# A change to a kernel

A Trainium2 kernel in Tile. Each change is traced through the code before it is run; then its result is given, and at the end why.

## The inputs

From the reference program:

~~~python
kernel_name = 'mk_xattn_ffn_d1_seqx_r4_6fd75a'
~~~

The reference program's inputs, by name, type and shape:

~~~text
x: float32 [1, 2048, 256]
ctx_1024: float32 [1, 1601, 256]
mask_BxS2_bk0: bool [1, 1601]
L0_xattn_ln_x_g: float32 [256]
L0_xattn_ln_x_b: float32 [256]
L0_xattn_ln_l_g: float32 [256]
L0_xattn_ln_l_b: float32 [256]
L0_xattn_q_gamma: float32 [64]
L0_xattn_k_gamma: float32 [64]
L0_xattn_W_q: float32 [256, 256]
L0_xattn_W_kv: float32 [256, 512]
L0_xattn_W_out: float32 [256, 256]
L0_xattn_b_out: float32 [256]
L0_ffn_w1: float32 [1024, 256]
L0_ffn_conv_w: float32 [1024, 1, 3]
L0_ffn_conv_b: float32 [1024]
L0_ffn_w2: float32 [256, 1024]
~~~

## The kernel

This version passes the check below. Parts that the changes do not touch are left out, as marked.

~~~python
import math
from contextlib import ExitStack
import concourse.bass as bass
import concourse.tile as tile
from concourse import mybir
from concourse.bass import ts
from concourse.masks import make_identity
from concourse._compat import with_exitstack
F32 = mybir.dt.float32
BF16 = mybir.dt.bfloat16
I32 = mybir.dt.int32
U8 = mybir.dt.uint8
AF = mybir.ActivationFunctionType
ALU = mybir.AluOpType
AX = mybir.AxisListType
PSUM = bass.MemoryType.PSUM
P = 128
FMAX = 3.4028234663852886e38
MAGIC = 12582912.0
LN_EPS = 1e-5
LAG = 30.0
RMS_EPS = 1e-8
QUANT_EPS = 1e-5
# ... lines 24 to 46 left out
):
    nc = tc.nc
    _, NL, D = x.shape
    NX = latent_ctx.shape[1]
    DH = q_gamma.shape[0]
    H = D // DH
    NPAIR = H * DH // P
    ND = D // P
    HID = w1.shape[0]
    NH = HID // P
    NQB = NL // P
    G = 256
    QPG = G // P
    NG = NL // G
    QW = 512
    NU = NL // QW
    NSUB = QW // P
    assert QW == 512 and NSUB * D == NPAIR * QW
    assert D == 256 and NPAIR == 2 and NL % 512 == 0
    x_t = x.rearrange("o (n p) d -> p (o n) d", p=P)
    out_t = out.rearrange("o (n p) d -> p (o n) d", p=P)
    NCB = (NX + P - 1) // P
    NLB = NL // P
    NKB = NCB + NLB
    NK = NKB * P
    const = ctx.enter_context(tc.tile_pool(name="const", bufs=1))
    sm = ctx.enter_context(tc.tile_pool(name="sm", bufs=4))
    ident = const.tile([P, P], F32, name="ident")
    make_identity(nc, ident)
    ident16 = const.tile([P, P], BF16, name="ident16")
    nc.vector.tensor_copy(ident16, ident)
    ones = const.tile([P, P], F32, name="ones")
    nc.gpsimd.memset(ones, 1.0)
    ones16 = const.tile([P, P], BF16, name="ones16")
    nc.vector.memset(ones16, 1.0)
    neg_half = const.tile([P, 2 * H], F32, name="neg_half")
    nc.gpsimd.memset(neg_half, -0.5)
    def inverse_root(x, floor, op, rows, shape, gpsimd=nc.gpsimd):
        gpsimd.tensor_scalar(x, x, floor, None, op)
        e = neg_half[:rows, : shape[-1]] if len(shape) == 1 else neg_half[
            :rows, : shape[0] * shape[1]
        ].rearrange("p (a b) -> p a b", a=shape[0])
        gpsimd.tensor_tensor(x, x, e, ALU.pow)
    wo_sb = const.tile([P, ND, D], F32, name="wo_sb")
    bo_sb = const.tile([P, D], F32, name="bo_sb")
    w1T = const.tile([P, ND, HID], BF16, name="w1T")
    w2T = const.tile([P, NH, D], BF16, name="w2T")
    cw_sb = const.tile([P, NH, 3], F32, name="cw_sb")
    cb_sb = const.tile([P, NH], F32, name="cb_sb")
    w_mean = const.tile([P, 2], F32, name="w_mean")
    maskc = const.tile([P, NCB], F32, name="maskc")
    OFF = 16
    xq_all = const.tile([P, ND, NL + 2 * OFF], BF16, name="xq_all")
    units1 = const.tile([P, NQB], F32, name="units1")
    for edge in (OFF - 1, OFF + NL):
        nc.gpsimd.memset(xq_all[:, :, edge : edge + 1], 0.0)
    q_un = [const.tile([P, NPAIR * QW], F32, name=f"q_un{g}") for g in range(NU)]
    qT = [t.rearrange("p (j q) -> p j q", j=NPAIR) for t in q_un]
    x1 = [q_un[qb // NSUB].rearrange("p (s d) -> p s d", d=D)[:, qb % NSUB, :] for qb in range(NQB)]
    NC = QW // 32
    sel = const.tile([P, NC], F32, name="sel")
# ... lines 108 to 110 left out
    second = const.tile([P, 1], F32, name="second")
    nc.vector.memset(second, 0.0)
    for base in (32, 96):
        nc.vector.memset(second[base : base + 32, :], -1.0)
    att = ExitStack()
    keys = att.enter_context(tc.tile_pool(name="keys", bufs=1))
    kT = keys.tile([P, NPAIR, NK], F32, name="kT")
    v_sb = keys.tile([P, NKB, D], F32, name="v_sb")
    if NX % P:
        nc.gpsimd.memset(kT[:, :, NX : NCB * P], 0.0)
        nc.gpsimd.memset(v_sb[:, NCB - 1, :], 0.0)
    mxp = att.enter_context(tc.tile_pool(name="mxp", bufs=2))
    ps_1 = ctx.enter_context(tc.tile_pool(name="ps_1", bufs=1, space=PSUM))
    ps_b = att.enter_context(tc.tile_pool(name="ps_b", bufs=3, space=PSUM))
    ps_o = att.enter_context(tc.tile_pool(name="ps_o", bufs=1, space=PSUM))
    def big(name):
        return ps_b.tile([P, 2, 512], F32, tag="big", name=name)
    def bank(name, shape, dtype=F32):
        return ps_1.tile(shape, dtype, tag="bank", name=name)
    def halves(hh):
        return slice(hh * DH, (hh + 1) * DH)
    class InOrder:
        def __init__(self, engine):
            self.engine = engine
        def __getattr__(self, name):
            def call(*args, **kwargs):
                return tc.keep_in_program_order(getattr(self.engine, name)(*args, **kwargs))
            return call
    tensor, vector = InOrder(nc.tensor), InOrder(nc.vector)
    scalar, gpsimd = InOrder(nc.scalar), InOrder(nc.gpsimd)
    units = [(g, pr) for g in range(NU) for pr in range(NPAIR)]
    looked = [NCB] if behind is not None else [*range(NCB, NKB), *range(NCB)]
    NLK = len(looked)
    mxs = {}
    if behind is not None:
        lag = const.tile([P, len(units) * NKB], F32, name="lag")
    def raw_scores(u, j, st, start=True, tensor=tensor):
        g, pr = units[u]
        for hh in range(2):
            tensor.matmul(
                st[:, hh, :], kT[halves(hh), pr, ts(j, P)], qT[g][halves(hh), pr, :],
                start=start, stop=True,
            )
    def look(u, n, free=False):
        j = looked[n]
        if n == 0:
            mxs[u] = mxp.tile([P, 2, NC, NLK], F32, tag="mxs", name="mxs")
        st = big("sa")
        raw_scores(u, j, st, tensor=nc.tensor if free else tensor)
        if j < NCB:
            sg = mxp.tile([P, 2, QW], F32, tag="sg", name="sg")
# ... lines 162 to 170 left out
    def column_maxima(u, vector=vector):
        m1 = sm.tile([P, 2 * NC], F32, tag="m1", name="m1", bufs=2)
        vector.tensor_reduce(
            m1, mxs.pop(u).rearrange("p h c j -> p (h c) j"), AX.X, ALU.max
        )
        m4 = sm.tile([P, 4, 2 * NC], F32, tag="m4", name="m4", bufs=2)
        vector.tensor_copy(m4, m1.unsqueeze(1).to_broadcast([P, 4, 2 * NC]))
        return m4
    def transpose_maxima(m4, tensor=tensor):
        tp = bank("tpm", [P, 2, P])
        tensor.transpose(tp[:, 0, :], m4.rearrange("p a b -> p (a b)"), ident)
        return tp
    def row_maxima(tp, vector=vector):
        nm = sm.tile([P, 32], F32, tag="nm", name="nm", bufs=2)
        hi = sm.tile([P, 32], BF16, tag="hi", name="hi", bufs=2)
        for dst in (hi, nm):
            vector.tensor_reduce(
                dst, tp[:, 0, :].rearrange("p (a i) -> p i a", a=4), AX.X, ALU.max,
                negate=True,
            )
        return tp, nm, hi
    def place_maxima(u, tp, nm, hi, vector=vector):
        val = tp[:, 1, :32]
        vector.scalar_tensor_tensor(val, hi, second, nm, ALU.mult, ALU.add)
        rows = sm.tile([P, NC, 32], BF16, tag="rows", name="rows", bufs=2)
        vector.tensor_tensor(
            rows, val.unsqueeze(1).to_broadcast([P, NC, 32]),
            sel.unsqueeze(2).to_broadcast([P, NC, 32]), ALU.mult,
        )
        shifts[u] = rows.rearrange("p c i -> p (c i)")
    with tc.tile_pool(name="pro", bufs=1, side="right") as pro, tc.tile_pool(
        name="pw", bufs=2, side="right"
    ) as pw:
# ... lines 204 to 210 left out
        def load(i):
            latent, t0, nb, rows = groups[i]
            t = pw.tile([P, 4, D], F32, tag="tok", name="tok", bufs=8)
            if latent:
                nc.sync.dma_start(t, x_t[:, t0 // P : t0 // P + 4, :])
            else:
                nc.sync.dma_start(
                    t[:rows, :nb, :],
                    latent_ctx[0, t0 : t0 + nb * rows, :].rearrange("(b p) d -> p b d", p=rows),
                )
            toks[i] = t
        load(0)
        load(1)
        def column(name, src):
            t = pro.tile([P, ND], F32, name=name)
            nc.scalar.dma_start(t, src.rearrange("(c p) -> p c", p=P))
            return t
        def head_column(name, src):
            t = pro.tile([P, 1], F32, name=name)
            for i in range(P // DH):
                nc.scalar.dma_start(t[i * DH : (i + 1) * DH, :], src.rearrange("(d o) -> d o", o=1))
            return t
        lg, lb = column("lg", ln_l_g), column("lb", ln_l_b)
        wkv_sb = pro.tile([P, ND, 2 * D], F32, name="wkv_sb")
        nc.scalar.dma_start(wkv_sb, w_kv.rearrange("(c p) o -> p c o", p=P))
        wq_sb = pro.tile([P, ND, D], F32, name="wq_sb")
# ... lines 237 to 239 left out
        mask8c = pro.tile([P, NCB], U8, name="mask8c")
# ... lines 241 to 251 left out
        def normalize(i):
            latent, _, nb, rows = groups[i]
            t = toks[i]
            st = pw.tile([P, 4, 6], F32, tag="st", name="st")
            mv = pw.tile([P, 4, 2], F32, tag="mv", name="mv")
            rs = pw.tile([P, 4], F32, tag="rs", name="rs")
# ... lines 258 to 273 left out
        def to_features(i):
# ... lines 275 to 278 left out
            feats[i] = pw.tile([P, ND, 512], F32, tag="feat", name="feat")
# ... lines 280 to 291 left out
        def head_norm(src, nb, rows, gamma, dst, then):
            raw = pw.tile([P, 2, D], F32, tag="raw", name="raw", bufs=4)
            sq = pw.tile([P, 2, D], F32, tag="sq", name="sq")
            ss = pw.tile([P, 2, H], F32, tag="ss", name="ss", bufs=4)
# ... lines 296 to 303 left out
            def finish():
                nn = pw.tile([P, 2, D], F32, tag="nn", name="nn")
# ... lines 306 to 310 left out
                tp = ps_o.tile([P, NPAIR, 2 * P], F32, tag="ot", name="tph")
# ... lines 312 to 320 left out
        def project_kv(j, nb, rows, feat, c0):
# ... lines 322 to 332 left out
            )
        def project_q(qb, feat, c0):
            qp = bank("qp", [P, 2, D])
            for b in range(2):
                for c in range(ND):
                    nc.tensor.matmul(
                        qp[:, b, :], feat[:, c, c0 + b * P : c0 + (b + 1) * P], wq_sb[:, c, :],
                        start=(c == 0), stop=(c == ND - 1),
                    )
            g, s = divmod(qb, NSUB)
            head_norm(qp, 2, P, qg, qT[g][:, :, s * P : (s + 2) * P], lambda: None)
        def parts(i):
            latent, t0, nb, rows = groups[i]
            feat = feats.pop(i)
            if latent:
                for b in range(0, nb, 2):
                    yield lambda b=b: project_q(t0 // P + b, feat, b * P)
            for b in range(0, nb, 2):
                n = min(2, nb - b)
                j = t0 // P + b + (NCB if latent else 0)
                yield lambda j=j, n=n, b=b: project_kv(j, n, rows, feat, b * P)
        w_parts = [[], []]
        def fetch_weights():
            for i, w in enumerate((w1, w2)):
                src = w.rearrange("(k a p) d -> p k a d", p=P, k=2)
                for k in range(2):
                    t = pro.tile([P, 4 * D], F32, name=f"w_sb{i}{k}")
                    nc.sync.dma_start(t.rearrange("p (a d) -> p a d", d=w.shape[1]), src[:, k])
                    w_parts[i].append(t)
        def weight_steps(i):
            part = pro.tile([P, 2], F32, name=f"part{i}")
            wr = pro.tile([P, 1], F32, name=f"wr{i}")
            wi = pro.tile([P, NH * D], BF16, name=f"wi{i}")
# ... lines 366 to 390 left out
        def first_maxima():
            for n in range(NLK):
                look(0, n, free=True)
            mx = transpose_maxima(column_maxima(0, nc.vector), nc.tensor)
            place_maxima(0, *row_maxima(mx, nc.vector), nc.vector)
# ... lines 396 to 401 left out
        for i in range(len(groups)):
# ... lines 403 to 406 left out
            for n, part in enumerate(parts(i)):
# ... lines 408 to 414 left out
                if len(later) > 2:
                    later.pop(0)()
            if i == 1 and NLK == 1:
                first_maxima()
        while later:
            later.pop(0)()
        for step in weight_work:
            next(step)
        if NLK > 1:
            first_maxima()
    plan = {}
    FRONT, MID, END = range(3)
    def at(k, call, when):
        plan.setdefault((k, when), []).append(call)
    def quant_scales(amax, n, vector=nc.vector):
        vector.tensor_scalar(amax, amax, QUANT_EPS, None, ALU.max)
        sc = sm.tile([P, QPG], F32, tag="qsc", name="qsc")
        vector.reciprocal(sc[:, :n], amax)
        vector.tensor_scalar(sc[:, :n], sc[:, :n], 127.0, None, ALU.mult)
        return sc
    def product_units(amax, i):
        vector.tensor_scalar(amax, amax, w_mean[:, i : i + 1], 1.0 / 127.0, ALU.mult, ALU.mult)
    def as_rows(cols, n):
        cm = sm.tile([P, QPG, P], F32, tag="cm", name="cm", bufs=2)
        for i in range(n):
            gpsimd.tensor_scalar(cm[:, i, :], ones, cols[:, i : i + 1], None, ALU.mult)
        return cm
    def repeat_rows(tp, cm):
        for i in range(QPG):
            tensor.transpose(tp[:, i, :], cm[:, i, :], ident)
    wk = ctx.enter_context(tc.tile_pool(name="wk", bufs=1, side="right"))
    ptp = ctx.enter_context(tc.tile_pool(name="ptp", bufs=8, side="right"))
    acp = ctx.enter_context(tc.tile_pool(name="acp", bufs=2, side="right"))
    with att:
        def scores(u, j):
            st = big("st")
            rows = shifts[u]
            for hh in range(2):
                tensor.matmul(
                    st[:, hh, :], ones16[halves(hh), :], rows[halves(hh), :],
                    start=True, stop=False,
                )
            raw_scores(u, j, st, start=False)
            return st
        def exponential(u, j, st):
            pt = ptp.tile([P, 2, QW], F32, tag="pt", name="pt")
            i = u * NKB + j
            scalar.activation(
                pt, st, AF.Exp, bias=maskc[:, j : j + 1] if j < NCB else 0.0,
                accum_out=None if behind is None else lag[:, i : i + 1],
            )
            return pt
        def attend(u, j, pt, ot, first, last):
            g, pr = units[u]
            for hh in range(2):
                h = 2 * pr + hh
                tensor.matmul(
                    ot[halves(hh), :], v_sb[:, j, h * DH : (h + 1) * DH], pt[:, hh, :],
                    start=first, stop=last,
                )
        def add_dma(dst, src, first=False):
            if first:
                gpsimd.dma_start(dst, src)
            else:
                gpsimd.dma_start(dst, src, accum_op=ALU.add)
        def add_up(k, b, n, pt, sums):
            acc, acd, acp_ = sums
            if n == 0 or n == 2:
                add_dma(sums[(b + n // 2) % 2], pt, b < 2)
            elif b == 0:
                gpsimd.tensor_copy(acp_, pt)
            else:
                gpsimd.tensor_tensor(acp_, acp_, pt, ALU.add)
        def finish_unit(k, sums, dst):
            box = {}
            acc, acd, acp_ = sums
            def denominators():
                box["dn"] = bank("dn", [P, QW])
                for hh in range(2):
                    tensor.matmul(
                        box["dn"][halves(hh), :], ones[:, :DH], acc[:, hh, :],
                        start=True, stop=True,
                    )
            def divide():
                vector.reciprocal(box["dn"], box["dn"])
                vector.tensor_tensor(dst, dst, box["dn"], ALU.mult)
            at(k + 1, lambda: add_dma(acd, acp_), FRONT)
            at(k + 3, lambda: add_dma(acc, acd), FRONT)
            at(k + 5, denominators, MID)
            at(k + 5, divide, END)
        def finish_block(k, qb, oT, sub):
            box = {}
            def project_out():
                box["po"] = bank("po", [P, D])
                for c in range(ND):
                    tensor.matmul(
                        box["po"], oT[:, c, ts(sub, P)], wo_sb[:, c, :],
                        start=(c == 0), stop=(c == ND - 1),
                    )
            def residual():
                vector.tensor_tensor(x1[qb], box["po"], x1[qb], ALU.add)
                st = sm.tile([P, 6], F32, tag="st3", name="st3")
                box["mv"] = sm.tile([P, 2], F32, tag="mv3", name="mv3")
                vector.bn_stats(st, x1[qb])
                vector.bn_aggr(box["mv"], st)
            def inverse_deviation():
                inverse_root(box["mv"][:, 1:2], LN_EPS, ALU.add, P, (1,), gpsimd)
            def normalize():
                box["y"] = wk.tile([P, D], F32, tag="y", name="y")
                vector.tensor_scalar(
                    box["y"], x1[qb], box["mv"][:, 0:1], box["mv"][:, 1:2], ALU.subtract, ALU.mult
                )
                vector.tensor_reduce(
                    units1[:, qb : qb + 1], box["y"], AX.X, ALU.max, apply_absolute_value=True
                )
                box["sc"] = quant_scales(units1[:, qb : qb + 1], 1, vector)
            def quantize():
                vector.tensor_scalar(box["y"], box["y"], box["sc"][:, 0:1], None, ALU.mult)
                box["yq"] = wk.tile([P, D], BF16, tag="yq", name="yq", bufs=2)
                vector.tensor_scalar(box["yq"], box["y"], MAGIC, -MAGIC, ALU.add, ALU.add)
            def transpose():
                t0 = OFF + qb * P
                for c in range(ND):
                    tc.keep_in_program_order(nc.sync.dma_start(
                        xq_all[:, c, t0 : t0 + P], box["yq"][:, ts(c, P)], transpose=True
                    ))
            def bias():
                gpsimd.tensor_tensor(x1[qb], x1[qb], bo_sb, ALU.add)
            for n, call in (
                (-1, bias), (0, project_out), (0, residual), (1, inverse_deviation), (2, normalize),
                (2, quantize), (2, transpose),
            ):
                at(k + n, call, MID if call is project_out else END)
        assert NKB == 29 and NCB == 13
        beats = [[NCB + i, i] for i in range(NCB)] + [list(range(2 * NCB, NKB))]
        NB = len(beats)
        AHEAD = NCB - 3 if NLK > 1 else 1
        pts = {}
        def unit_beat(k):
            u, b = divmod(k, NB)
            return (u, b, beats[b]) if u < len(units) else (u, b, [])
        for j in beats[0]:
            pts[0, j] = exponential(0, j, scores(0, j))
        oT = mx = ot = sums = None
        for k in range(len(units) * NB):
            u, b, blocks = unit_beat(k)
            v, _, following = unit_beat(k + 1)
            g, pr = units[u]
            ahead = u + 1 < len(units)
            if b == 0:
                if pr == 0:
                    oT = wk.tile([P, NPAIR, QW], F32, tag="oT", name="oT", bufs=2)
                ot = ps_o.tile([P, QW], F32, tag="ot", name="ot")
                sums = [
                    acp.tile([P, 2, QW], F32, tag=t, name=t) for t in ("acc", "acd", "acp")
                ]
            for call in plan.pop((k, FRONT), []):
                call()
            for n, j in enumerate(blocks):
                add_up(k, b, n, pts[u, j], sums)
            for j in following:
                pts[v, j] = exponential(v, j, scores(v, j))
            if ahead:
                for n in range(NLK):
                    if n * AHEAD // NLK == b:
                        look(u + 1, n)
                if b == AHEAD:
                    mx = column_maxima(u + 1)
            for call in plan.pop((k, MID), []):
                call()
            for n, j in enumerate(blocks):
                attend(u, j, pts.pop((u, j)), ot, (b, n) == (0, 0), (b, n) == (NB - 1, 2))
            if b == NB - 1:
                vector.tensor_copy(oT[:, pr, :], ot)
            for call in plan.pop((k, END), []):
                call()
            if ahead and b == AHEAD + 1:
                mx = transpose_maxima(mx)
            if ahead and b == AHEAD + 2:
                place_maxima(u + 1, *row_maxima(mx))
            if b == NB - 1:
                finish_unit(k + 1, sums, oT[:, pr, :])
                if pr == NPAIR - 1:
                    nc.sync.dma_start(
                        q_un[g].rearrange("p (s d) -> p s d", d=D), x_t[:, ts(g, NSUB), :]
                    )
                    for sub in range(NSUB):
                        finish_block(k + 8 + 2 * sub, g * NSUB + sub, oT, sub)
    fp = ctx.enter_context(tc.tile_pool(name="fp", bufs=2))
    ps_h = ctx.enter_context(tc.tile_pool(name="ps_h", bufs=2, space=PSUM))
    ps_f = ctx.enter_context(tc.tile_pool(name="ps_f", bufs=2, space=PSUM))
    ps_y = ctx.enter_context(tc.tile_pool(name="ps_y", bufs=1, space=PSUM))
    ib_all = fp.tile([P, NL + 2], F32, name="ib_all", bufs=1)
    for edge in (0, NL + 1):
        nc.gpsimd.memset(ib_all[:, edge : edge + 1], 0.0)
    NP = NH // 2
    groups_ = [{} for _ in range(NG)]
    chunk = {}
    def small(name):
        return ps_f.tile([P, QPG, P], F32, tag="small", name=name)
    def unit_rows(g):
        cols = units1[:, g * QPG : (g + 1) * QPG]
        product_units(cols, 0)
        groups_[g]["cm"] = as_rows(cols, QPG)
    def unit_spread(g):
        tb = small("tpu")
        repeat_rows(tb, groups_[g].pop("cm"))
        scalar.copy(ib_all[:, 1 + g * G : 1 + (g + 1) * G], tb.rearrange("p i t -> p (i t)"))
    def hidden(s):
        g, c = s // NP, s % NP * 2
        ph = ps_h.tile([P, 2, 512], F32, tag="ph", name="ph")
        for j in range(2):
            for k in range(ND):
                tensor.matmul(
                    ph[:, j, : G + 2], w1T[:, k, ts(c + j, P)],
                    xq_all[:, k, OFF - 1 + g * G : OFF + 1 + g * G + G], start=(k == 0), stop=(k == ND - 1),
                )
        chunk[s] = {"ph": ph}
    def dequantize(s):
        t0 = s // NP * G
        h = fp.tile([P, 2, G + 2], F32, tag="h", name="h", bufs=3)
        vector.tensor_tensor(
            h, chunk[s].pop("ph")[:, :, : G + 2],
            ib_all[:, t0 : t0 + G + 2].unsqueeze(1).to_broadcast([P, 2, G + 2]), ALU.mult,
        )
        chunk[s]["h"] = h
    def taps(s):
        c = s % NP * 2
        h = chunk[s]["h"]
        pre = fp.tile([P, 2, G], F32, tag="pre", name="pre", bufs=3)
        side = fp.tile([P, 3, G], F32, tag="side", name="side", bufs=2)
        for j in range(2):
            scalar.activation(
                pre[:, j, :], h[:, j, 1 : G + 1], AF.Identity,
                bias=cb_sb[:, c + j : c + j + 1], scale=cw_sb[:, c + j, 1:2],
            )
            scalar.activation(side[:, j, :], h[:, j, 0:G], AF.Copy, scale=cw_sb[:, c + j, 0:1])
        scalar.activation(side[:, 2, :], h[:, 1, 2 : G + 2], AF.Copy, scale=cw_sb[:, c + 1, 2:3])
        chunk[s].update(pre=pre, side=side)
    def last_tap(s):
        c = s % NP * 2
        h, pre, side = chunk[s]["h"], chunk[s]["pre"], chunk[s]["side"]
        gpsimd.tensor_tensor(side[:, 1, :], side[:, 1, :], side[:, 2, :], ALU.add)
        vector.scalar_tensor_tensor(
            pre[:, 0, :], h[:, 0, 2 : G + 2], cw_sb[:, c, 2:3], pre[:, 0, :], ALU.mult, ALU.add
        )
        gpsimd.tensor_tensor(pre, pre, side[:, 0:2, :], ALU.add)
    def silu(s):
        g, c = s // NP, s % NP * 2
        if c == 0:
            groups_[g]["t"] = fp.tile([P, G, NH], F32, tag="t", name="t", bufs=3)
        t = groups_[g]["t"][:, :, c : c + 2]
        scalar.activation(t.rearrange("p t c -> p c t"), chunk.pop(s)["pre"], AF.Silu)
    def magnitudes(g):
        b = groups_[g]
        b["m"] = fp.tile([P, G], F32, tag="m", name="m")
        vector.tensor_reduce(b["m"], b["t"], AX.X, ALU.max, apply_absolute_value=True)
    def columns(g):
        b = groups_[g]
        b["tp"] = small("tpa")
        for i in range(QPG):
            tensor.transpose(b["tp"][:, i, :], b["m"][:, ts(i, P)], ident)
    def scales(g):
        b = groups_[g]
        b["unit"] = sm.tile([P, QPG], F32, tag="am2", name="am2")
        vector.tensor_reduce(b["unit"], b.pop("tp"), AX.X, ALU.max)
        sc = quant_scales(b["unit"], QPG, vector)
        b["cm"] = as_rows(sc, QPG)
        product_units(b["unit"], 1)
    def scales_spread(g):
        b = groups_[g]
        b["tb"] = small("tpb")
        repeat_rows(b["tb"], b.pop("cm"))
    def rounding(g, i):
        b = groups_[g]
        part = b["t"][:, ts(i, P), :]
        vector.tensor_tensor(
            part, part, b["tb"][:, i, :].unsqueeze(2).to_broadcast([P, P, NH]), ALU.mult
        )
        if i == 0:
            b["hq"] = fp.tile([P, G, NH], BF16, tag="hq", name="hq")
        vector.tensor_scalar(b["hq"][:, ts(i, P), :], part, MAGIC, -MAGIC, ALU.add, ALU.add)
    def product(g):
        b = groups_[g]
        b["py"] = ps_y.tile([P, QPG, D], F32, tag="py", name="py")
        for i in range(QPG):
            for c in range(NH):
                tensor.matmul(
                    b["py"][:, i, :], b["hq"][:, ts(i, P), c], w2T[:, c, :],
                    start=(c == 0), stop=(c == NH - 1),
                )
    def residual_out(g):
        b = groups_[g]
        for i in range(QPG):
            qb = g * QPG + i
            res = fp.tile([P, D], F32, tag="res", name="res", bufs=3)
            vector.scalar_tensor_tensor(
                res, b["py"][:, i, :], b["unit"][:, i : i + 1], x1[qb], ALU.mult, ALU.add
            )
            nc.sync.dma_start(out_t[:, qb, :], res)
    later_pieces = {
        6: (magnitudes,), 7: (columns, scales),
        8: (scales_spread, lambda g: rounding(g, 0)), 9: (lambda g: rounding(g, 1),),
        10: (product,), 11: (residual_out,),
    }
    last = NG * NP
    def slot(s):
        if s == 0:
            unit_spread(0)
            unit_spread(1)
            hidden(0)
        if 0 <= s - 2 < last:
            silu(s - 2)
        if s < last:
            dequantize(s)
            taps(s)
        if s % NP == 3 and s // NP + 2 < NG:
            unit_rows(s // NP + 2)
        if 0 <= s - 1 < last:
            last_tap(s - 1)
        for g in range(NG):
            for call in later_pieces.get(s - g * NP, ()):
                call(g)
            if g > 1 and s == (g - 2) * NP + 3:
                unit_spread(g)
        if s + 1 < last:
            hidden(s + 1)
    unit_rows(0)
    unit_rows(1)
    for s in range(last + NP + 4):
        for when in (FRONT, MID):
            for call in plan.pop((len(units) * NB + s, when), []):
                call()
        slot(s)
        for call in plan.pop((len(units) * NB + s, END), []):
            call()
    assert not plan
    if behind is not None:
        worst = sm.tile([P, 1], F32, tag="worst", name="worst")
        nc.vector.tensor_reduce(worst, lag, AX.X, ALU.max)
        nc.vector.tensor_scalar(worst, worst, math.exp(LAG), None, ALU.is_gt)
        many = ps_f.tile([P, QPG, P], F32, tag="small", name="many")
        nc.tensor.matmul(many[:, 0, 0:1], ones, worst, start=True, stop=True)
        nc.vector.tensor_copy(behind, many[:, 0, 0:1])
@with_exitstack
def kernel_body(ctx: ExitStack, tc: tile.TileContext, *args: bass.AP):
    flags = ctx.enter_context(tc.tile_pool(name="flags", bufs=1))
    behind = flags.tile([P, 1], I32, name="behind")
    layer(tc, *args, behind)
    count = tc.nc.values_load(behind[0:1, 0:1], min_val=0, max_val=P)
    with tc.If(count > 0):
        layer(tc, *args, None)
_INS = [
    'x', 'ctx_1024', 'mask_BxS2_bk0',
# ... lines 769 to 772 left out
_OUTS = [((1, 2048, 256), 'float32')]
def kernel(**inputs):
# ... lines 775 to 781 left out
    for name in _INS:
        a = _np.ascontiguousarray(inputs[name])
        arrays[f"in_{name}_dram"] = a
        args.append(nc.dram_tensor(f"in_{name}_dram", a.shape, _mybir.dt.from_np(a.dtype), kind="ExternalInput").ap())
    for i, (shape, dtype) in enumerate(_OUTS):
        dt = _mybir.dt.from_np(_np.dtype(dtype))
        args.append(nc.dram_tensor(f"out_{i}_dram", shape, dt, kind="ExternalOutput").ap())
# ... lines 789 to 794 left out
~~~

## The check

Each version is built for the chip and then run in the instruction-level simulator with its race detector on. The run must end, and the outputs must be finite and agree with the reference within bounds. A version can fail by a data race, a semaphore race, a deadlock, NaN or inf, wrong values, a read of memory that it has not written, or a refusal by the build. The simulator fills memory that was never written with NaN and refuses most reads of bytes that still belong to an earlier tile. Tile gives a tile its slot at its first write; tiles of one tag take their slots in the order in which the code first writes them, while other ready work may be reordered; a deadlock over slots is found when the kernel is built. The race detector takes semaphore waits and drains, with what follows from them, as order. Queue order serves between TensorE's matmuls and transposes, except in the row-tile case below; on another engine it does not order a compute instruction's write after an earlier compute instruction's read, whatever the distance. It also counts as data races, when nothing orders them, two engines on one PSUM bank and 32-partition quadrant, reads included; two matmuls from different row tiles of one tiling mode into one bank and quadrant; and two Pool instructions in which different Q7 cores both read or both write the same 16 partitions, the cores being counted from each operand's start partition. A wait on an engine's compute instruction covers its earlier compute instructions. Most reads of SBUF or PSUM bytes last written under another tensor's name are refused, padding included.

## Change 1, to the kernel above

~~~diff
--- before.py
+++ after.py
@@ -73,8 +73,6 @@
     sm = ctx.enter_context(tc.tile_pool(name="sm", bufs=4))
     ident = const.tile([P, P], F32, name="ident")
     make_identity(nc, ident)
-    ident16 = const.tile([P, P], BF16, name="ident16")
-    nc.vector.tensor_copy(ident16, ident)
     ones = const.tile([P, P], F32, name="ones")
     nc.gpsimd.memset(ones, 1.0)
     ones16 = const.tile([P, P], BF16, name="ones16")
@@ -119,7 +117,7 @@
     if NX % P:
         nc.gpsimd.memset(kT[:, :, NX : NCB * P], 0.0)
         nc.gpsimd.memset(v_sb[:, NCB - 1, :], 0.0)
-    mxp = att.enter_context(tc.tile_pool(name="mxp", bufs=2))
+    mxp = att.enter_context(tc.tile_pool(name="mxp", bufs=1 if behind is None else 2))
     ps_1 = ctx.enter_context(tc.tile_pool(name="ps_1", bufs=1, space=PSUM))
     ps_b = att.enter_context(tc.tile_pool(name="ps_b", bufs=3, space=PSUM))
     ps_o = att.enter_context(tc.tile_pool(name="ps_o", bufs=1, space=PSUM))
@@ -423,7 +421,7 @@
         if NLK > 1:
             first_maxima()
     plan = {}
-    FRONT, MID, END = range(3)
+    FRONT, MID, END, LATE = range(4)
     def at(k, call, when):
         plan.setdefault((k, when), []).append(call)
     def quant_scales(amax, n, vector=nc.vector):
@@ -443,7 +441,9 @@
         for i in range(QPG):
             tensor.transpose(tp[:, i, :], cm[:, i, :], ident)
     wk = ctx.enter_context(tc.tile_pool(name="wk", bufs=1, side="right"))
-    ptp = ctx.enter_context(tc.tile_pool(name="ptp", bufs=8, side="right"))
+    ptp = ctx.enter_context(
+        tc.tile_pool(name="ptp", bufs=4 if behind is None else 6, side="right")
+    )
     acp = ctx.enter_context(tc.tile_pool(name="acp", bufs=2, side="right"))
     with att:
         def scores(u, j):
@@ -477,31 +477,34 @@
                 gpsimd.dma_start(dst, src)
             else:
                 gpsimd.dma_start(dst, src, accum_op=ALU.add)
-        def add_up(k, b, n, pt, sums):
-            acc, acd, acp_ = sums
-            if n == 0 or n == 2:
+        def add_up(b, n, pt, sums):
+            if n != 1:
                 add_dma(sums[(b + n // 2) % 2], pt, b < 2)
-            elif b == 0:
-                gpsimd.tensor_copy(acp_, pt)
+        def add_up_vector(b, pt, sums):
+            if b == 0:
+                vector.tensor_copy(sums[2], pt)
             else:
-                gpsimd.tensor_tensor(acp_, acp_, pt, ALU.add)
-        def finish_unit(k, sums, dst):
+                vector.tensor_tensor(sums[2], sums[2], pt, ALU.add)
+        def finish_unit(k, sums, dst, end):
             box = {}
-            acc, acd, acp_ = sums
+            acc, acd, acv = sums
             def denominators():
                 box["dn"] = bank("dn", [P, QW])
-                for hh in range(2):
-                    tensor.matmul(
-                        box["dn"][halves(hh), :], ones[:, :DH], acc[:, hh, :],
-                        start=True, stop=True,
-                    )
+                terms = [acv, acc, acd] if end else [acc]
+                for n, term in enumerate(terms):
+                    for hh in range(2):
+                        tensor.matmul(
+                            box["dn"][halves(hh), :], ones[:, :DH], term[:, hh, :],
+                            start=(n == 0), stop=(n == len(terms) - 1),
+                        )
             def divide():
                 vector.reciprocal(box["dn"], box["dn"])
                 vector.tensor_tensor(dst, dst, box["dn"], ALU.mult)
-            at(k + 1, lambda: add_dma(acd, acp_), FRONT)
-            at(k + 3, lambda: add_dma(acc, acd), FRONT)
-            at(k + 5, denominators, MID)
-            at(k + 5, divide, END)
+            if not end:
+                at(k + 1, lambda: add_dma(acd, acv), FRONT)
+                at(k + 3, lambda: add_dma(acc, acd), FRONT)
+            at(k if end else k + 5, denominators, MID)
+            at(k if end else k + 5, divide, END)
         def finish_block(k, qb, oT, sub):
             box = {}
             def project_out():
@@ -530,7 +533,7 @@
                 box["sc"] = quant_scales(units1[:, qb : qb + 1], 1, vector)
             def quantize():
                 vector.tensor_scalar(box["y"], box["y"], box["sc"][:, 0:1], None, ALU.mult)
-                box["yq"] = wk.tile([P, D], BF16, tag="yq", name="yq", bufs=2)
+                box["yq"] = wk.tile([P, D], BF16, tag="yq", name="yq")
                 vector.tensor_scalar(box["yq"], box["y"], MAGIC, -MAGIC, ALU.add, ALU.add)
             def transpose():
                 t0 = OFF + qb * P
@@ -538,13 +541,143 @@
                     tc.keep_in_program_order(nc.sync.dma_start(
                         xq_all[:, c, t0 : t0 + P], box["yq"][:, ts(c, P)], transpose=True
                     ))
+            def unit_row():
+                product_units(units1[:, qb : qb + 1], 0)
+                box["cm"] = as_rows(units1[:, qb : qb + 1], 1)
+            def unit_spread():
+                tb = bank("tpu", [P, P])
+                tensor.transpose(tb, box["cm"][:, 0, :], ident)
+                scalar.copy(ib_all[:, 1 + qb * P : 1 + (qb + 1) * P], tb)
             def bias():
                 gpsimd.tensor_tensor(x1[qb], x1[qb], bo_sb, ALU.add)
             for n, call in (
                 (-1, bias), (0, project_out), (0, residual), (1, inverse_deviation), (2, normalize),
-                (2, quantize), (2, transpose),
+                (2, quantize), (2, transpose), (2, unit_row), (3, unit_spread),
             ):
                 at(k + n, call, MID if call is project_out else END)
+        fp = att.enter_context(tc.tile_pool(name="fp", bufs=2))
+        ib_all = fp.tile([P, NL + 2], F32, name="ib_all", bufs=1)
+        for edge in (0, NL + 1):
+            nc.gpsimd.memset(ib_all[:, edge : edge + 1], 0.0)
+        NP = NH // 2
+        NC2 = NH // 2
+        groups_ = [{} for _ in range(NG)]
+        chunk = {}
+        def hidden(s):
+            g, c = s // NP, s % NP * 2
+            ph = big("ph")
+            for j in range(2):
+                for k in range(ND):
+                    tensor.matmul(
+                        ph[:, j, : G + 2], w1T[:, k, ts(c + j, P)],
+                        xq_all[:, k, OFF - 1 + g * G : OFF + 1 + g * G + G], start=(k == 0), stop=(k == ND - 1),
+                    )
+            chunk[s] = {"ph": ph}
+        def dequantize(s):
+            t0 = s // NP * G
+            h = fp.tile([P, 2, G + 2], F32, tag="h", name="h")
+            vector.tensor_tensor(
+                h, chunk[s].pop("ph")[:, :, : G + 2],
+                ib_all[:, t0 : t0 + G + 2].unsqueeze(1).to_broadcast([P, 2, G + 2]), ALU.mult,
+            )
+            chunk[s]["h"] = h
+        def first_taps(s):
+            c = s % NP * 2
+            h = chunk[s]["h"]
+            pre = fp.tile([P, 2, G], F32, tag="pre", name="pre", bufs=3)
+            side = fp.tile([P, 3, G], F32, tag="side", name="side")
+            chunk[s].update(pre=pre, side=side)
+            for j in range(2):
+                scalar.activation(
+                    pre[:, j, :], h[:, j, 1 : G + 1], AF.Identity,
+                    bias=cb_sb[:, c + j : c + j + 1], scale=cw_sb[:, c + j, 1:2],
+                )
+            scalar.activation(side[:, 0, :], h[:, 0, 0:G], AF.Copy, scale=cw_sb[:, c, 0:1])
+        def second_taps(s):
+            c = s % NP * 2
+            h, side = chunk[s]["h"], chunk[s]["side"]
+            scalar.activation(side[:, 1, :], h[:, 1, 0:G], AF.Copy, scale=cw_sb[:, c + 1, 0:1])
+            scalar.activation(side[:, 2, :], h[:, 1, 2 : G + 2], AF.Copy, scale=cw_sb[:, c + 1, 2:3])
+        def last_tap(s):
+            c = s % NP * 2
+            h, pre, side = chunk[s]["h"], chunk[s]["pre"], chunk[s]["side"]
+            gpsimd.tensor_tensor(side[:, 1, :], side[:, 1, :], side[:, 2, :], ALU.add)
+            vector.scalar_tensor_tensor(
+                pre[:, 0, :], h[:, 0, 2 : G + 2], cw_sb[:, c, 2:3], pre[:, 0, :], ALU.mult, ALU.add
+            )
+            gpsimd.tensor_tensor(pre, pre, side[:, 0:2, :], ALU.add)
+        def silu(s):
+            g, c = s // NP, s % NP * 2
+            if c % NC2 == 0:
+                t = fp.tile([P, G, NC2], F32, tag="t", name="t", bufs=4)
+                groups_[g].setdefault("t", []).append(t)
+            t = groups_[g]["t"][-1][:, :, c % NC2 : c % NC2 + 2]
+            scalar.activation(t.rearrange("p t c -> p c t"), chunk.pop(s)["pre"], AF.Silu)
+        def magnitudes(g, i):
+            b = groups_[g]
+            m = fp.tile([P, G], F32, tag="m", name="m")
+            vector.tensor_reduce(m, b["t"][i], AX.X, ALU.max, apply_absolute_value=True)
+            if i:
+                vector.tensor_tensor(m, m, b["m"], ALU.max)
+            b["m"] = m
+        def columns(g):
+            b = groups_[g]
+            b["tp"] = bank("tpa", [P, QPG, P])
+            for i in range(QPG):
+                tensor.transpose(b["tp"][:, i, :], b["m"][:, ts(i, P)], ident)
+        def scales(g):
+            b = groups_[g]
+            b["unit"] = sm.tile([P, QPG], F32, tag="am2", name="am2")
+            vector.tensor_reduce(b["unit"], b.pop("tp"), AX.X, ALU.max)
+            sc = quant_scales(b["unit"], QPG, vector)
+            b["cm"] = as_rows(sc, QPG)
+            product_units(b["unit"], 1)
+        def rounding(g):
+            b = groups_[g]
+            tb = bank("tpb", [P, QPG, P])
+            repeat_rows(tb, b.pop("cm"))
+            for t in b["t"]:
+                vector.tensor_tensor(
+                    t, t, tb.rearrange("p i t -> p (i t)").unsqueeze(2).to_broadcast([P, G, NC2]),
+                    ALU.mult,
+                )
+            b["hq"] = fp.tile([P, G, NH], BF16, tag="hq", name="hq", bufs=1)
+            for i, t in enumerate(b["t"]):
+                vector.tensor_scalar(b["hq"][:, :, ts(i, NC2)], t, MAGIC, -MAGIC, ALU.add, ALU.add)
+        def product(g, i):
+            b = groups_[g]
+            if i == 0:
+                b["py"] = big("py")[:, :QPG, :D]
+            for c in range(NH):
+                tensor.matmul(
+                    b["py"][:, i, :], b["hq"][:, ts(i, P), c], w2T[:, c, :],
+                    start=(c == 0), stop=(c == NH - 1),
+                )
+        def residual_out(g):
+            b = groups_[g]
+            for i in range(QPG):
+                qb = g * QPG + i
+                res = fp.tile([P, D], F32, tag="res", name="res")
+                vector.scalar_tensor_tensor(
+                    res, b["py"][:, i, :], b["unit"][:, i : i + 1], x1[qb], ALU.mult, ALU.add
+                )
+                nc.sync.dma_start(out_t[:, qb, :], res)
+        def feed_forward(g, k, pace):
+            for n in range(NP):
+                s, t = g * NP + n, k + n * pace
+                for m, call in (
+                    (-1, hidden), (0, dequantize), (0, first_taps), (1, second_taps), (1, last_tap),
+                    (3, silu),
+                ):
+                    at(t + m, lambda call=call, s=s: call(s), LATE)
+                if n % 2:
+                    at(t + 4, lambda n=n: magnitudes(g, n // 2), LATE)
+            t = k + (NP - 1) * pace
+            for m, call in (
+                (5, columns), (5, scales), (6, rounding), (7, lambda g: product(g, 0)),
+                (8, lambda g: product(g, 1)), (9, residual_out),
+            ):
+                at(t + m, lambda call=call: call(g), LATE)
         assert NKB == 29 and NCB == 13
         beats = [[NCB + i, i] for i in range(NCB)] + [list(range(2 * NCB, NKB))]
         NB = len(beats)
@@ -555,6 +688,8 @@
             return (u, b, beats[b]) if u < len(units) else (u, b, [])
         for j in beats[0]:
             pts[0, j] = exponential(0, j, scores(0, j))
+        for g, k in enumerate((43, 67, 75, 95, 103, 118, 126, 134)):
+            feed_forward(g, k, 2)
         oT = mx = ot = sums = None
         for k in range(len(units) * NB):
             u, b, blocks = unit_beat(k)
@@ -566,12 +701,12 @@
                     oT = wk.tile([P, NPAIR, QW], F32, tag="oT", name="oT", bufs=2)
                 ot = ps_o.tile([P, QW], F32, tag="ot", name="ot")
                 sums = [
-                    acp.tile([P, 2, QW], F32, tag=t, name=t) for t in ("acc", "acd", "acp")
+                    acp.tile([P, 2, QW], F32, tag=t, name=t) for t in ("acc", "acd", "acv")
                 ]
             for call in plan.pop((k, FRONT), []):
                 call()
             for n, j in enumerate(blocks):
-                add_up(k, b, n, pts[u, j], sums)
+                add_up(b, n, pts[u, j], sums)
             for j in following:
                 pts[v, j] = exponential(v, j, scores(v, j))
             if ahead:
@@ -583,179 +718,40 @@
             for call in plan.pop((k, MID), []):
                 call()
             for n, j in enumerate(blocks):
-                attend(u, j, pts.pop((u, j)), ot, (b, n) == (0, 0), (b, n) == (NB - 1, 2))
+                attend(u, j, pts[u, j], ot, (b, n) == (0, 0), (b, n) == (NB - 1, 2))
             if b == NB - 1:
                 vector.tensor_copy(oT[:, pr, :], ot)
             for call in plan.pop((k, END), []):
                 call()
+            add_up_vector(b, pts[u, blocks[1]], sums)
+            for j in blocks:
+                del pts[u, j]
             if ahead and b == AHEAD + 1:
-                mx = transpose_maxima(mx)
-            if ahead and b == AHEAD + 2:
-                place_maxima(u + 1, *row_maxima(mx))
+                place_maxima(u + 1, *row_maxima(transpose_maxima(mx)))
             if b == NB - 1:
-                finish_unit(k + 1, sums, oT[:, pr, :])
+                finish_unit(k + 1, sums, oT[:, pr, :], not ahead)
                 if pr == NPAIR - 1:
                     nc.sync.dma_start(
                         q_un[g].rearrange("p (s d) -> p s d", d=D), x_t[:, ts(g, NSUB), :]
                     )
                     for sub in range(NSUB):
-                        finish_block(k + 8 + 2 * sub, g * NSUB + sub, oT, sub)
-    fp = ctx.enter_context(tc.tile_pool(name="fp", bufs=2))
-    ps_h = ctx.enter_context(tc.tile_pool(name="ps_h", bufs=2, space=PSUM))
-    ps_f = ctx.enter_context(tc.tile_pool(name="ps_f", bufs=2, space=PSUM))
-    ps_y = ctx.enter_context(tc.tile_pool(name="ps_y", bufs=1, space=PSUM))
-    ib_all = fp.tile([P, NL + 2], F32, name="ib_all", bufs=1)
-    for edge in (0, NL + 1):
-        nc.gpsimd.memset(ib_all[:, edge : edge + 1], 0.0)
-    NP = NH // 2
-    groups_ = [{} for _ in range(NG)]
-    chunk = {}
-    def small(name):
-        return ps_f.tile([P, QPG, P], F32, tag="small", name=name)
-    def unit_rows(g):
-        cols = units1[:, g * QPG : (g + 1) * QPG]
-        product_units(cols, 0)
-        groups_[g]["cm"] = as_rows(cols, QPG)
-    def unit_spread(g):
-        tb = small("tpu")
-        repeat_rows(tb, groups_[g].pop("cm"))
-        scalar.copy(ib_all[:, 1 + g * G : 1 + (g + 1) * G], tb.rearrange("p i t -> p (i t)"))
-    def hidden(s):
-        g, c = s // NP, s % NP * 2
-        ph = ps_h.tile([P, 2, 512], F32, tag="ph", name="ph")
-        for j in range(2):
-            for k in range(ND):
-                tensor.matmul(
-                    ph[:, j, : G + 2], w1T[:, k, ts(c + j, P)],
-                    xq_all[:, k, OFF - 1 + g * G : OFF + 1 + g * G + G], start=(k == 0), stop=(k == ND - 1),
-                )
-        chunk[s] = {"ph": ph}
-    def dequantize(s):
-        t0 = s // NP * G
-        h = fp.tile([P, 2, G + 2], F32, tag="h", name="h", bufs=3)
-        vector.tensor_tensor(
-            h, chunk[s].pop("ph")[:, :, : G + 2],
-            ib_all[:, t0 : t0 + G + 2].unsqueeze(1).to_broadcast([P, 2, G + 2]), ALU.mult,
-        )
-        chunk[s]["h"] = h
-    def taps(s):
-        c = s % NP * 2
-        h = chunk[s]["h"]
-        pre = fp.tile([P, 2, G], F32, tag="pre", name="pre", bufs=3)
-        side = fp.tile([P, 3, G], F32, tag="side", name="side", bufs=2)
-        for j in range(2):
-            scalar.activation(
-                pre[:, j, :], h[:, j, 1 : G + 1], AF.Identity,
-                bias=cb_sb[:, c + j : c + j + 1], scale=cw_sb[:, c + j, 1:2],
-            )
-            scalar.activation(side[:, j, :], h[:, j, 0:G], AF.Copy, scale=cw_sb[:, c + j, 0:1])
-        scalar.activation(side[:, 2, :], h[:, 1, 2 : G + 2], AF.Copy, scale=cw_sb[:, c + 1, 2:3])
-        chunk[s].update(pre=pre, side=side)
-    def last_tap(s):
-        c = s % NP * 2
-        h, pre, side = chunk[s]["h"], chunk[s]["pre"], chunk[s]["side"]
-        gpsimd.tensor_tensor(side[:, 1, :], side[:, 1, :], side[:, 2, :], ALU.add)
-        vector.scalar_tensor_tensor(
-            pre[:, 0, :], h[:, 0, 2 : G + 2], cw_sb[:, c, 2:3], pre[:, 0, :], ALU.mult, ALU.add
-        )
-        gpsimd.tensor_tensor(pre, pre, side[:, 0:2, :], ALU.add)
-    def silu(s):
-        g, c = s // NP, s % NP * 2
-        if c == 0:
-            groups_[g]["t"] = fp.tile([P, G, NH], F32, tag="t", name="t", bufs=3)
-        t = groups_[g]["t"][:, :, c : c + 2]
-        scalar.activation(t.rearrange("p t c -> p c t"), chunk.pop(s)["pre"], AF.Silu)
-    def magnitudes(g):
-        b = groups_[g]
-        b["m"] = fp.tile([P, G], F32, tag="m", name="m")
-        vector.tensor_reduce(b["m"], b["t"], AX.X, ALU.max, apply_absolute_value=True)
-    def columns(g):
-        b = groups_[g]
-        b["tp"] = small("tpa")
-        for i in range(QPG):
-            tensor.transpose(b["tp"][:, i, :], b["m"][:, ts(i, P)], ident)
-    def scales(g):
-        b = groups_[g]
-        b["unit"] = sm.tile([P, QPG], F32, tag="am2", name="am2")
-        vector.tensor_reduce(b["unit"], b.pop("tp"), AX.X, ALU.max)
-        sc = quant_scales(b["unit"], QPG, vector)
-        b["cm"] = as_rows(sc, QPG)
-        product_units(b["unit"], 1)
-    def scales_spread(g):
-        b = groups_[g]
-        b["tb"] = small("tpb")
-        repeat_rows(b["tb"], b.pop("cm"))
-    def rounding(g, i):
-        b = groups_[g]
-        part = b["t"][:, ts(i, P), :]
-        vector.tensor_tensor(
-            part, part, b["tb"][:, i, :].unsqueeze(2).to_broadcast([P, P, NH]), ALU.mult
-        )
-        if i == 0:
-            b["hq"] = fp.tile([P, G, NH], BF16, tag="hq", name="hq")
-        vector.tensor_scalar(b["hq"][:, ts(i, P), :], part, MAGIC, -MAGIC, ALU.add, ALU.add)
-    def product(g):
-        b = groups_[g]
-        b["py"] = ps_y.tile([P, QPG, D], F32, tag="py", name="py")
-        for i in range(QPG):
-            for c in range(NH):
-                tensor.matmul(
-                    b["py"][:, i, :], b["hq"][:, ts(i, P), c], w2T[:, c, :],
-                    start=(c == 0), stop=(c == NH - 1),
-                )
-    def residual_out(g):
-        b = groups_[g]
-        for i in range(QPG):
-            qb = g * QPG + i
-            res = fp.tile([P, D], F32, tag="res", name="res", bufs=3)
-            vector.scalar_tensor_tensor(
-                res, b["py"][:, i, :], b["unit"][:, i : i + 1], x1[qb], ALU.mult, ALU.add
-            )
-            nc.sync.dma_start(out_t[:, qb, :], res)
-    later_pieces = {
-        6: (magnitudes,), 7: (columns, scales),
-        8: (scales_spread, lambda g: rounding(g, 0)), 9: (lambda g: rounding(g, 1),),
-        10: (product,), 11: (residual_out,),
-    }
-    last = NG * NP
-    def slot(s):
-        if s == 0:
-            unit_spread(0)
-            unit_spread(1)
-            hidden(0)
-        if 0 <= s - 2 < last:
-            silu(s - 2)
-        if s < last:
-            dequantize(s)
-            taps(s)
-        if s % NP == 3 and s // NP + 2 < NG:
-            unit_rows(s // NP + 2)
-        if 0 <= s - 1 < last:
-            last_tap(s - 1)
-        for g in range(NG):
-            for call in later_pieces.get(s - g * NP, ()):
-                call(g)
-            if g > 1 and s == (g - 2) * NP + 3:
-                unit_spread(g)
-        if s + 1 < last:
-            hidden(s + 1)
-    unit_rows(0)
-    unit_rows(1)
-    for s in range(last + NP + 4):
-        for when in (FRONT, MID):
-            for call in plan.pop((len(units) * NB + s, when), []):
+                        finish_block(
+                            k + 8 + 2 * sub if ahead else k + 2 + sub, g * NSUB + sub, oT, sub
+                        )
+            for call in plan.pop((k, LATE), []):
                 call()
-        slot(s)
-        for call in plan.pop((len(units) * NB + s, END), []):
-            call()
-    assert not plan
+        while plan:
+            k += 1
+            for when in (FRONT, MID, END, LATE):
+                for call in plan.pop((k, when), []):
+                    call()
     if behind is not None:
         worst = sm.tile([P, 1], F32, tag="worst", name="worst")
         nc.vector.tensor_reduce(worst, lag, AX.X, ALU.max)
         nc.vector.tensor_scalar(worst, worst, math.exp(LAG), None, ALU.is_gt)
-        many = ps_f.tile([P, QPG, P], F32, tag="small", name="many")
-        nc.tensor.matmul(many[:, 0, 0:1], ones, worst, start=True, stop=True)
-        nc.vector.tensor_copy(behind, many[:, 0, 0:1])
+        many = bank("many", [P, 1])
+        nc.tensor.matmul(many, ones, worst, start=True, stop=True)
+        nc.vector.tensor_copy(behind, many)
 @with_exitstack
 def kernel_body(ctx: ExitStack, tc: tile.TileContext, *args: bass.AP):
     flags = ctx.enter_context(tc.tile_pool(name="flags", bufs=1))
~~~

### Trace

1. Hunks in order.
- `ident16` and its copy are deleted.
- `mxp` gets one buffer in the fallback layer.
- A fourth phase, `LATE`, is added.
- `ptp` goes from 8 slots to 6 (main) or 4 (fallback).
- The third running sum becomes `acv`, added on VectorE after `attend`. The last unit sums three terms by matmul.
- `yq` drops to one buffer. `unit_row` and `unit_spread` join each block.
- The feed-forward moves inside `att`. `ph` and `py` use tag `big`, the small PSUM tiles use `bank`, and `t` is split into two halves with bufs=4.
- Groups start at beats 43, 67, 75, 95, 103, 118, 126, 134.
- The loop tail drains `plan`, and `many` comes from `bank`.

2. Sizes. `w_sb` is [P, 4*D] with k=2, so HID=1024, NH=8, NP=4, NC2=4. NL=2048, NU=4, 8 units, NB=14, so the main beats are 0..111. Taking DH=64, H=4.

3. SBUF in bytes per partition, main layer, padded to 32.
- const without `ident16`: 512+512+256+32+2048+1024+4096+4096+96+32+32+64+8320+64+16384+64+32+928 = 38592.
- sm: 256+1024+256+128+2048+128+2048+128·4 = 6400.
- keys: 2·29696 = 59392.
- mxp: `looked` is [NCB], so the `j < NCB` branch never makes `sg`. That leaves 256.
- wk: 1024+512+8192 = 9728. ptp: 24576. acp: 24576.
- fp: 8224+4160+6144+6144+16384+2048+4096+2048 = 49248.
- flags: 32.
- Total 212800. The limit is about 208 KiB, the usable size the Trainium skill's SBUF page gives. It fits, narrowly.
- Fallback: no `lag`, no `worst` (128), mxp 3712+4096, ptp 16384. Total 211104, which also fits. Const lines 108 to 110 are left out, but they sit between `sel` and `second`.

4. PSUM: `bank` 1, `big` 3·2 banks, `ot` 1, 8 in all. The ph matmuls write 258 fp32 into one bank for each j. py is `[:, :2, :256]` of a big tile, one bank for each i. Both are within bounds.

5. Does the fallback's `ptp` of 4 deadlock? At b=12 two tiles are live and three follow, five in all. The third exp waits for a slot from `attend` of the current beat. On TensorE that comes after the third `scores`, which needs only a big slot freed by the second exp. b=12 has no `look` (29 looks end at b=9) and no MID entry. The `attend` reads tiles already exponentiated, and the DMA of `blocks[0]` is queued earlier. The third exp can proceed.

6. At b=13, three are live and two follow. The fourth slot came free with `add_up_vector` at b=12. The second exp waits for `attend` of b=13. MID there may hold `project_out` (sub 3), whose `bank` predecessor is read by beat 12's END or LATE code, ahead of the blocked exp on ScalarE. No cycle. Main has 6 slots against 5 live.

7. Is `bank` ever held twice? `dn` is at b=5 and `po` at b=7, 9, 11, 13, each released at END. `unit_spread` falls at b=10, 12, 0, 2, where no MID tile is held. `transpose_maxima` comes after END, and `columns` and `rounding` consume within LATE. In the tail, beat 116 has po of sub 3 in MID and sub 0's `unit_spread` earlier in END than that residual. TensorE waits for the VectorE residual, and the VectorE work before it (normalize, quantize and unit_row of sub 1) needs neither that transpose nor its copy. That wait ends.

8. Is `big` exhausted? ph lives from LATE t-1 to LATE t, py from k+13 to k+15. For k=67 and 75, py starts at 80 and ph (n=3) also lives 80 to 81. That is two held, and one slot remains for scores and looks, each consumed before the next is made. 95/103, 118/126 and 126/134 have the same gap. A py never meets two ph tiles. Enough, though slow.

9. The fp rotations.
- h and side live from t to t+1 at pace 2, with 2 buffers.
- pre lives t to t+3, two live against 3.
- t halves are made at k+3 and k+7, released at k+12. The next group's come at k+11 and k+15, so at most 3 of 4.
- m: k+6, k+10, freed by k+11.
- hq: k+12 to k+14, next at k+20.
- cm: at most one from `scales` plus one from `unit_row`, against 2.
No release stands behind its waiting writer.

10. Are hidden's inputs written? Blocks transpose at K+2 and spread at K+3, with K = 14m+7+2·sub, or K = 113+sub for the last unit's blocks.
- Group 0 needs block 2: K=39, transpose 41, spread 42. Hidden is at 42 LATE, dequantize 43.
- Group 1 needs block 4: K=63, 65, 66, hidden 66 LATE.
- Group 3 needs block 8: 91, 93, 94, hidden 94 LATE.
- Group 5 needs block 12: K=113, 115, 116, hidden 117.
- Groups 2, 4, 6 have more room, and group 7 has the edge memset.
Every read follows its write in code, so Tile orders it.

11. Unit values. `quant_scales` clamps units1 and makes `sc`. `unit_row` then multiplies in place by w_mean/127, after `quantize` in END. `as_rows(..., 1)` fills only `cm[:, 0, :]`, and `unit_spread` transposes only that. Correct and written.

12. Halves of t. silu makes t at c=0 and 4, and `c % NC2` gives 0 or 2. magnitudes(0) at k+6 follows silu n=1 at k+5; magnitudes(1) at k+10 follows silu n=3 at k+9. The max of both halves goes to `columns`. `rounding` scales each half by tb [P,256,4] and fills hq at ts(i,4), all 8 chunks. There is one PSUM input per VectorE instruction.

13. Sums. b=0 sets acc, b=1 sets acd, b=13 adds to acd and acc; acv is copied at b=0 and added afterwards. For ordinary units acv goes into acd at K+1 and acd into acc at K+3, with `dn` at K+5. The end form accumulates acv, acc, acd with start only at n=0. hh=0 and hh=1 write different quadrants, so the second start clears nothing of the first, by the skill's PSUM zero region.

14. Tail: k continues from 111, and 112 holds `denominators`, `divide`, `bias`. po is at 113 to 116. Entries end at 149, so `while plan` terminates. x1 is overwritten only by the x load at b=13 of each pair, after both units' q reads. yq with one buffer waits for its transposes.

15. Uses of `ident16`: no printed line uses it. weight_steps and to_features are partly left out, and nothing is inferred from them.

16. Forecast: the riskiest accesses are the fallback's five pt tiles on four slots, closed by `attend` needing no later exp, and the 192-byte SBUF margin. No fault follows from the printed lines, so a pass is expected.

Verdict before the run: it passes the check (chance of passing: 82 in 100).

### Result

The version passed the check. It also gave the right result on a Trainium2 chip.

## Why change 1 passed

A near version deadlocked:

~~~text
DeadlockException: Deadlock detected!
Tile tpa_3564 (needed by I-3565, InstMatmult from kernel.py::135) is waiting for a slot of tag 'bank' of pool 'ps_1' (bufs=1); all of that tag's slots are held by tpm_3562.
If the tiles on a line above must be live at the same time, raise bufs= for their tag or give some of them another tag.
  line 787, in kernel: with _tile.TileContext(nc) as tc:
~~~

From that version to this one:

~~~diff
--- before.py
+++ after.py
@@ -728,7 +728,5 @@
                 del pts[u, j]
             if ahead and b == AHEAD + 1:
-                mx = transpose_maxima(mx)
-            if ahead and b == AHEAD + 2:
-                place_maxima(u + 1, *row_maxima(mx))
+                place_maxima(u + 1, *row_maxima(transpose_maxima(mx)))
             if b == NB - 1:
                 finish_unit(k + 1, sums, oT[:, pr, :], not ahead)
~~~

The easiest place to break was the one slot of tag `bank`. The change puts the feed-forward tiles `tpa`, `tpb` and `tpu` into it, beside the maxima tile `tpm`, so the last reader of one `bank` tile must not wait, through its data or the program order of its engine, for work that needs the next `bank` tile.

The line that keeps this is `place_maxima(u + 1, *row_maxima(transpose_maxima(mx)))`: `tpm` is written and last read before the `LATE` calls of the same beat. The near version transposed at `AHEAD + 1` and read at `AHEAD + 2`.

In the main layer `AHEAD` is 1, so `tpm` was held over the `LATE` calls of b=2. With NP=4 and pace 2, `columns` falls at start+11. For the group started at 75 that is beat 86 = 6·14+2, where unit 7 is still ahead. `tpa` then waits for `tpm`. The readers of `tpm` are VectorE calls kept in program order behind the `tensor_reduce` in `scales`, which reads `tpa`. That closes the cycle. The message names `tpa_3564` waiting and `tpm_3562` holding; the beat is likely, being derived from the code.

The kernel before the change also split the two calls, but was protected: its feed-forward tiles came from `ps_f`, and in the main layer its other `bank` tiles fell in other beats.

The deciding rule comes from the message and the check's slot rule: one slot, held until its last reader.

The trace in hindsight. The forecast was right. Step 7 decided it, but only partly: "`transpose_maxima` comes after END" omits that `row_maxima` and `place_maxima` finish with `tpm` before `LATE`, and step 16 ranks other risks highest. Step 14 is false: "x1 is overwritten only by the x load"; `bias` and `residual` also write `x1[qb]`, in order, harmlessly. The other counts hold: 212800 and 211104 bytes, last entry 149. The pass settles the slot doubts of the build, the space margin and the unused `ident16`, left open in step 15. The `mxp` total rested on a `look` partly left out.

To carry over. When tiles of moved code join a tag with bufs=1 and engines are kept in program order, list each beat's calls in code order, and check that every tile's last reader stands before the next tile's first write or, as with `po` and `tpu` at beat 116, waits for nothing that needs the next tile. Check above all a tile carried from one beat to the next.
